# A change to a kernel

A Trainium2 kernel in raw Bass. Each change is traced through the code before it is run; then its result is given, and at the end why.

## The inputs

From the reference program:

~~~python
kernel_name = 'mk_conv_attn_hybrid_d2_conv_nhwc128_r2_56ab4b'
~~~

The reference program's inputs, by name, type and shape:

~~~text
x: float32 [2, 32, 32, 64]
L0_conv_w_qkv: float32 [64, 192]
L0_conv_b_qkv: float32 [192]
L0_conv_rpb: float32 [4, 13, 13]
L0_conv_w_proj: float32 [64, 64]
L0_conv_b_proj: float32 [64]
L1_attn_ln_weight: float32 [64]
L1_attn_ln_bias: float32 [64]
L1_ffn_ffn_w1: float32 [33, 19, 64, 256]
L1_ffn_ffn_b1: float32 [33, 19, 256]
L1_ffn_ffn_w2: float32 [33, 19, 256, 64]
L1_ffn_ffn_b2: float32 [33, 19, 64]
L1_ffn_wq: float32 [33, 19, 64, 64]
L1_ffn_wk: float32 [33, 19, 64, 64]
L1_ffn_wv: float32 [33, 19, 64, 64]
L1_ffn_wo: float32 [33, 19, 64, 64]
L1_ffn_attn_mask: bool [33, 19]
L1_ffn_ffn_mask: bool [33, 19]
~~~

## The kernel

This version passes the check below. Parts that the changes do not touch are left out, as marked.

~~~python
import concourse.bass as bass
from concourse import mybir
from concourse.alu_op_type import AluOpType as ALU
from contextlib import ExitStack
F32 = mybir.dt.float32
F32R = mybir.dt.float32r
I32 = mybir.dt.int32
U32 = mybir.dt.uint32
U8 = mybir.dt.uint8
ACT = mybir.ActivationFunctionType
AX = mybir.AxisListType
B, IMG, C = 2, 32, 64
N = IMG * IMG
NT = N // 128
NH, KW = 4, 7
HD = C // NH
RW = 2 * KW - 1
WIN = KW * IMG
OUTSIDE = 1.0e30
NB, NOPS = 33, 19
HID = 256
DEAD = 1000.0
FIRST, REST = {}, {}
# ... lines 24 to 31 left out
REC = {"w1": (0, HID), "w2": (HID, HID + 2 * C), "b1": (HID + 2 * C, HID + 2 * C + 2), "b2": (HID + 2 * C + 2, HID + 2 * C + 3)}
NREC = HID + 2 * C + 3
PAD = IMG
def laid_out(i):
# ... lines 36 to 39 left out
    def put(name, v):
        to, cols = (first, FIRST) if name in FIRST else (rest, REST)
        lo, hi = cols[name]
        to[:v.shape[0], lo:hi] = v.reshape(v.shape[0], hi - lo)
    def diagonal(w):
        w = w.reshape(C, -1, C)
        out = np.zeros((B, C, w.shape[1], B, C), np.float32)
        for b in range(B):
            out[b, :, :, b, :] = w
        return out.reshape(B * C, -1)
# ... lines 50 to 63 left out
    put("qkb", np.tile(i["L0_conv_b_qkv"][:2 * C].reshape(2, C).T, (B, 1)))
# ... lines 65 to 82 left out
def first_row(r):
    return min(max(r - KW // 2, 0), IMG - KW)
ROWS = 8
GROUPS = IMG // ROWS
LANES = ROWS * IMG
def slot(r, kr):
    return kr - r + (KW // 2 if r // ROWS < GROUPS - 1 else KW - 1)
SLOTS = max(slot(r, first_row(r) + KW - 1) for r in range(IMG)) + 1
def key_rows(g):
    for kr in range(IMG):
        qs = [q for q in range(ROWS * g, ROWS * g + ROWS) if first_row(q) <= kr < first_row(q) + KW]
        if qs:
            yield kr, qs[0], len(qs)
def build(nc, x_tok, x_chan, first, rest, rec, rpb, masks, wq, wk, wv, wo, out):
    ctx = ExitStack()
    with ctx:
        def sb(name, shape, dt=F32):
            return ctx.enter_context(nc.sbuf_tensor(name, shape, dt))
        def sem(name):
            return ctx.enter_context(nc.semaphore(name))
        sfirst = sb("sfirst", [128, FIRST["all"][1]])
        srest = sb("srest", [128, REST["all"][1]])
        def kc(name, rows=128):
            t, cols = (sfirst, FIRST) if name in FIRST else (srest, REST)
            lo, hi = cols[name]
            return t[0:rows, lo:hi]
        ident = kc("ident")
# ... lines 110 to 114 left out
        bias = sb("bias", [128, RW, IMG])
        gstat = sb("gstat", [128, 2, 6])
        gmv = sb("gmv", [128, 2])
        gtmp = sb("gtmp", [128, 6])
        qbm = sb("qbm", [128, B * NH])
        gnT = sb("gnT", [128, N])
        kT = sb("kT", [128, N])
# ... lines 122 to 133 left out
        t1 = sb("t1", [128, NT, B, C])
        cen = sb("cen", [128, NT, B, C])
        minus_half = sb("minus_half", [128, 1])
        bst = sb("bst", [128, NT * B, 6])
        mv = sb("mv", [128, NT * B, 2])
        sd = sb("sd", [128, 2, NT * B])
        rstd = sb("rstd", [128, NT * B])
        rs = sb("rs", [128, 4, NT * B])
        xh = sb("xh", [128, B, N], F32R)
        xl = sb("xl", [128, B, N], F32R)
        xa = sb("xa", [128, B, N], F32R)
        sim1 = sb("sim1", [128, NT * N])
        rsum = sb("rsum", [128, B * NT])
        rinv = sb("rinv", [128, B * NT])
# ... lines 148 to 167 left out
        dia = vbd[:, 0:NT, :, :].rearrange("p t b c -> p t (b c)")
# ... lines 169 to 172 left out
        t2 = flatp[:, 0:N].rearrange("p (t b c) -> p t b c", **tokens)
# ... lines 174 to 180 left out
        H = att[:, :]
        xn2 = sim1[:, 0:2 * NT * B * C].rearrange("p (t b w) -> p t b w", t=NT, b=B)
# ... lines 183 to 185 left out
        PS = ctx.enter_context(nc.psum_tensor("PS", [128, 8 * 512], F32))
        def bank(i, n=1):
            return PS[:, 512 * i:512 * (i + n)]
# ... lines 189 to 193 left out
        pe_nT, pe_sim, pe_rB, pe_u, pe_y = sem("pe_nT"), sem("pe_sim"), sem("pe_rB"), sem("pe_u"), sem("pe_y")
        pe_hT, pe_row, pe_z, pe_h, pe_oT = sem("pe_hT"), sem("pe_row"), sem("pe_z"), sem("pe_h"), sem("pe_oT")
        pe_aqkv, pe_asc, pe_atr, pe_ao, pe_ay = sem("pe_aqkv"), sem("pe_asc"), sem("pe_atr"), sem("pe_ao"), sem("pe_ay")
        chain, dve_zero, dve_rs = sem("chain"), sem("dve_zero"), sem("dve_rs")
# ... lines 198 to 201 left out
        dve_ve0, dve_ve1, dve_xn, dve_xa, dve_dia, dve_r, dve_xc, dve_y, dve_h0 = (
            sem("dve_ve0"), sem("dve_ve1"), sem("dve_xn"), sem("dve_xa"), sem("dve_dia"), sem("dve_r"), sem("dve_xc"),
            sem("dve_y"), sem("dve_h0"))
        h_ready, decided, w_live, dve_z, dve_o = sem("h_ready"), sem("decided"), sem("w_live"), sem("dve_z"), sem("dve_o")
        dve_aqkv, dve_amx, dve_apn, dve_apt, dve_ao = (sem("dve_aqkv"), sem("dve_amx"), sem("dve_apn"), sem("dve_apt"),
                                                       sem("dve_ao"))
        act_sd, act_q, act_k, act_p, act_rb = sem("act_sd"), sem("act_q"), sem("act_k"), sem("act_p"), sem("act_rb")
        act_sqrt, act_xh, act_e, act_f, act_us = (sem("act_sqrt"), sem("act_xh"), sem("act_e"),
                                                          sem("act_f"), sem("act_us"))
        act_z, act_ap = sem("act_z"), sem("act_ap")
        pool_xb, pool_d, pool_xn, pool_t1b, pool_t2, pool_h0 = sem("pool_xb"), sem("pool_d"), sem("pool_xn"), sem("pool_t1b"), sem("pool_t2"), sem("pool_h0")
        pool_links, act_v = sem("pool_links"), sem("act_v")
        aw_v = [w.rearrange("s o c d -> (s o) c d") for w in (wq, wk, wv, wo)]
        NQ = 2
        HALF = N // NQ
        def pending(eng, reg):
            k = eng.snap(reg, min_val=0, max_val=4 * NB - 1)
            return k
        def hold(eng, s, value):
            eng.wait_ge(s, value)
            eng.sem_inc(held, 1)
        block = ctx.enter_context(nc.Block())
        @block.sync
        def _(sp):
            sp.dma_start(xchan[:, :], x_chan).then_inc(d_x, 16)
            sp.dma_start(sfirst[:, :], first).then_inc(d_first, 16)
            for h in range(NH):
                src = bass.AP(rpb.tensor, rpb.offset + h * (RW * RW + 2 * PAD) + PAD + (KW - 1) - (IMG - 1),
                              [[1, IMG], [RW, RW], [1, IMG]])
                sp.dma_start(rawbias[IMG * h:IMG * h + IMG, :, :], src).then_inc(d_rpb, 16)
            sp.dma_start(srest[:, :], rest).then_inc(d_rest, 16)
            sp.dma_start(xtok[:, :, :, :], x_tok).then_inc(d_xtok, 16)
            sp.dma_start(m8[:, :, :], masks).then_inc(d_mask, 16)
            n = sp.alloc_register("sp_n")
            nf = sp.alloc_register("sp_nf")
            na = sp.alloc_register("sp_na")
            for r in (n, nf, na):
                sp.reg_mov(r, 0)
            key = sp.alloc_register("sp_key")
            sp.wait_ge(decided, 1)
            sp.reg_load(key, ctl[0:1, 0:1])
            with sp.While(lambda: sp.snap(key) < 4 * NB):
                k = pending(sp, key)
                op = sp.value_load(ix8[0:1, 0:1], min_val=0, max_val=NOPS - 1)
                row = sp.snap((k // 4) * NOPS + op, min_val=0, max_val=NB * NOPS - 1)
                with sp.If(k % 2 == 1):
                    sp.wait_ge(pe_ay, sp.snap(na) * NQ + 1)
                    for i in range(4):
                        for b in range(B):
                            sp.dma_start(aw[C * b:C * b + C, i, b, :],
                                         aw_v[i][bass.ds(row, 1), :, :].rearrange("u c d -> (u c) d")).then_inc(d_aw, 16)
                    sp.reg_add(na, na, 1)
                with sp.If((k // 2) % 2 == 1):
                    sp.wait_ge(w_live, sp.snap(nf) + 1)
                    sp.dma_start(stage[:, :], rec[bass.ds(row, 1), :, :].rearrange("u p w -> (u p) w")).then_inc(d_w, 16)
                    sp.reg_add(nf, nf, 1)
                sp.reg_add(n, n, 1)
                hold(sp, decided, sp.snap(n) + 1)
                sp.reg_load(key, ctl[0:1, 0:1])
            for j in range(NQ):
                sp.wait_ge(dve_o, j + 1)
                sp.dma_start(out[:, 4 * j:4 * j + 4, :, :], cen[:, 4 * j:4 * j + 4, :, :]).then_inc(d_out, 16)
            sp.wait_ge(d_out, 16 * NQ)
        @block.gpsimd
        def _(pool):
            made = [0]
            def then(ins):
                made[0] += 1
                ins.then_inc(pool_links, 1)
                pool.wait_ge(pool_links, made[0])
            nc.gpsimd.memset(qbd[C:2 * C, :, 0, :, :], 0.0).then_inc(zeroed, 1)
            pool.wait_ge(zeroed, 1)
            nc.gpsimd.memset(vbd[:, :, :, :], 0.0).then_inc(zeroed, 1)
            pool.wait_ge(zeroed, 2)
            nc.gpsimd.memset(w1z[:, :, :], 0.0)
            nc.gpsimd.memset(aw[:, :, :, :], 0.0)
# ... lines 278 to 280 left out
            pool.sem_inc(zeroed, 1)
            pool.wait_ge(d_xtok, 16)
            pool.wait_ge(dve_brow, 1)
            nc.gpsimd.tensor_tensor(xtok[:, :, :, :].rearrange("p t b c -> p (t b) c"),
                                    xtok[:, :, :, :].rearrange("p t b c -> p (t b) c"),
                                    brow[:, :].unsqueeze(1).broadcast_to([128, NT * B, C]), ALU.add).then_inc(pool_xb, 1)
            def diagonals(g):
                pool.wait_ge(dve_ri, g + 1)
                if g >= 2:
                    pool.wait_ge(pe_rb, g - 1)
                for b in range(B):
                    ins = nc.gpsimd.tensor_tensor(
                        dinv[:, g % 2, b, :, :],
                        kc("eye32").unsqueeze(1).broadcast_to([128, ROWS, IMG]),
                        prinv[:, ROWS * g:ROWS * g + ROWS, b].unsqueeze(2).broadcast_to([128, ROWS, IMG]), ALU.mult)
                ins.then_inc(pool_d, 1)
            def norm1(g):
                cols = slice(4 * g, 4 * g + 4)
                pool.wait_ge(dve_rs, g + 1)
                then(nc.gpsimd.tensor_tensor(rs[:, 2:4, cols], rs[:, 0:2, cols],
                                             minus_half[:, 0:1].unsqueeze(2).broadcast_to([128, 2, 4]), ALU.pow))
                wide = [128, 4, C]
                flat = "p t b c -> p (t b) c"
                then(nc.gpsimd.tensor_tensor(cen[:, 2 * g:2 * g + 2, :, :].rearrange(flat), t1[:, 2 * g:2 * g + 2, :, :].rearrange(flat),
                                             mv[:, cols, 0].unsqueeze(2).broadcast_to(wide), ALU.subtract))
                nc.gpsimd.tensor_tensor(a[:, 2 * g:2 * g + 2, :, :].rearrange(flat), cen[:, 2 * g:2 * g + 2, :, :].rearrange(flat),
                                        rs[:, 2, cols].unsqueeze(2).broadcast_to(wide), ALU.mult)
                twice = [128, 4, 2, C]
                nc.gpsimd.tensor_tensor(xn2[:, 2 * g:2 * g + 2, :, :].rearrange("p t b (k c) -> p (t b) k c", k=2),
                                        cen[:, 2 * g:2 * g + 2, :, :].rearrange(flat).unsqueeze(2).broadcast_to(twice),
                                        rs[:, 3, cols].unsqueeze(2).unsqueeze(3).broadcast_to(twice), ALU.mult)
                pool.drain()
                pool.sem_inc(pool_xn, 1)
            diagonals(0)
# ... lines 315 to 321 left out
            nc.gpsimd.tensor_tensor(t1b[:, :, :, :].rearrange("p t b c -> p (t b) c"), t1[:, :, :, :].rearrange("p t b c -> p (t b) c"),
                                    kc("lnb").unsqueeze(1).broadcast_to([128, NT * B, C]), ALU.add).then_inc(pool_t1b, 1)
            wide = [128, NT // 2, C]
            def half(j):
                return slice(4 * j, 4 * j + 4), slice(4 * B * j, 4 * B * j + 4 * B, B)
            def inverse_root(n, cols):
                pool.wait_ge(dve_ve0, n)
                then(nc.gpsimd.tensor_tensor(rstd[:, cols], sd[:, 0, cols], minus_half[:, 0:1].broadcast_to([128, NT // 2]), ALU.pow))
            for j in range(NQ):
# ... lines 331 to 335 left out
                then(nc.gpsimd.tensor_tensor(of, of, kc("lnw").unsqueeze(1).broadcast_to(wide), ALU.mult))
                nc.gpsimd.tensor_tensor(t2[:, t, 0, :], of, t1b[:, t, 0, :], ALU.add).then_inc(pool_t2, 1)
            for j in range(NQ):
                t, cols = half(j)
                inverse_root(NQ + j + 1, cols)
                pool.wait_ge(pool_t2, j + 1)
                of = y[:, t, 0, :]
                then(nc.gpsimd.tensor_tensor(of, t2[:, t, 0, :], mv[:, cols, 0].unsqueeze(2).broadcast_to(wide), ALU.subtract))
                nc.gpsimd.tensor_tensor(xn[:, t, 0, :], of, rstd[:, cols].unsqueeze(2).broadcast_to(wide), ALU.mult).then_inc(pool_h0, 1)
        @block.tensor
        def _(pe):
# ... lines 347 to 349 left out
            nc.tensor.matmul(bank(2)[:, 0:1], kc("pairavg"), gmv[:, 0:1], start=True, stop=True).then_inc(pe_avg, 1)
            pe.wait_ge(dve_avg, 2)
            nc.tensor.matmul(bank(2)[:, 1:2], kc("pairavg"), gtmp[:, 1:2], start=True, stop=True).then_inc(pe_avg, 1)
# ... lines 353 to 359 left out
            def values(r):
                for h in range(NH):
                    ins = nc.tensor.matmul(bank(0, 2)[IMG * h:IMG * h + IMG, IMG * r:IMG * r + IMG],
                                           gnT[:, IMG * r:IMG * r + IMG],
                                           wqkv[:, 2, :].rearrange("p (b c) -> p b c", b=B)[:, :, HD * h:HD * h + HD],
                                           start=True, stop=True)
                if r % 16 == 15:
                    ins.then_inc(pe_v, 1)
            RING = (2, 3, 7)
            def scores(r):
                if r >= len(RING):
                    pe.wait_ge(dve_s, B * (r - len(RING) + 1))
                elif r == 2:
                    pe.wait_ge(act_k, 2)
                for b in range(B):
                    ins = nc.tensor.matmul(bank(RING[r % 3])[:, 256 * b:256 * b + WIN],
                                           qbd[:, r, b, :, :].rearrange("p h w -> p (h w)"),
                                           kT[:, IMG * first_row(r):IMG * first_row(r) + WIN],
                                           start=True, stop=True)
                ins.then_inc(pe_s, 1)
            def norms(g):
                pe.wait_ge(pool_d, g + 1)
                if g >= 1:
                    pe.wait_ge(dve_t1, g)
                    pe.wait_ge(act_rb, g)
                for b in range(B):
                    ins = nc.tensor.matmul(bank(6)[C * b:C * b + C, 0:LANES], kc("vmask")[:, 0:C],
                                           dinv[:, g % 2, b, :, :].rearrange("p r w -> p (r w)"), start=True, stop=True)
                ins.then_inc(pe_rb, 1)
            def weighted(g):
                pieces = list(key_rows(g))
                flat = probT[:, g % 2, :, :, :].rearrange("p r b w -> p (r b w)")
                for n, (kr, q, nq) in enumerate(pieces):
                    q0 = q - ROWS * g
                    for b in range(B):
                        base = (q0 * B + b) * SLOTS * IMG + slot(q, kr) * IMG
                        rhs = bass.AP(flat.tensor, flat.offset + base, [flat.ap[0], [(B * SLOTS - 1) * IMG, nq], [1, IMG]])
                        ins = nc.tensor.matmul(bank(4 + g % 2)[C * b:C * b + C, IMG * q0:IMG * (q0 + nq)],
                                               vbd[:, kr, b, :], rhs, start=n == 0, stop=n == len(pieces) - 1,
                                               skip_group_check=True)
                    if n == len(pieces) - 1:
                        ins.then_inc(pe_pv, 1)
                    yield
            def project(g):
                pe.wait_ge(dve_att, g + 1)
                pe.wait_ge(act_rb, g + 1)
                for t in (2 * g, 2 * g + 1):
                    ins = nc.tensor.matmul(bank(6)[:, LANES + 128 * (t % 2):LANES + 128 * (t % 2) + 128],
                                           att[:, 128 * t:128 * t + 128], wpr, start=True, stop=True)
                ins.then_inc(pe_pr, 1)
            def normal_tokens(j):
                pe.wait_ge(pool_xn, 2 * j + 2)
                for b in range(B):
                    for t in range(4 * j, 4 * j + 4):
                        to = bank(b) if j == 0 else bank(7 - b)
                        ins = nc.tensor.transpose(to[:, 128 * (t % 4):128 * (t % 4) + 128], xn2[:, t, b, :], ident)
                    ins.then_inc(pe_nT, 1)
            pe.wait_ge(d_rest, 16)
            nc.tensor.matmul(bank(3)[:, 0:C], kc("vb", C).broadcast_to([C, 128]), wpr[0:C, 0:C],
                             start=True, stop=True).then_inc(pe_vb, 1)
            for r in range(IMG // 2):
                values(r)
# ... lines 422 to 426 left out
            for r in range(IMG):
# ... lines 428 to 439 left out
                if rg == 3 and g >= 1:
                    for _ in work:
                        pass
                    pe.wait_ge(dve_t, 4 * g)
                    pe.wait_ge(act_v, min(g, 2))
                    if g == 1:
                        pe.wait_ge(act_q, 2)
# ... lines 447 to 455 left out
            for _ in work:
                pass
            project(GROUPS - 2)
            pe.wait_ge(dve_t, 4 * GROUPS)
            for _ in weighted(GROUPS - 1):
                pass
            norms(GROUPS - 1)
            normal_tokens(0)
            project(GROUPS - 1)
            pe.wait_ge(dve_t1, GROUPS)
            normal_tokens(1)
            def similarities(b, m):
                i = NT * b + m
                if m == 0:
                    pe.wait_ge(dve_xa, B + b + 1)
                if i >= 2:
                    pe.wait_ge(act_e, i - 1)
                for part, lhs in enumerate((xh, xl)):
                    for j in range(NQ):
                        ins = nc.tensor.matmul(bank(2 + 2 * (i % 2) + j), lhs[:, b, 128 * m:128 * m + 128],
                                               xa[:, b, HALF * j:HALF * j + HALF], start=part == 0, stop=part == 1)
                ins.then_inc(pe_sim, 1)
            def row_norms(b):
                pe.wait_ge(dve_dia, b + 1)
                if b == 1:
                    pe.wait_ge(act_e, B * NT)
                for j in range(NQ):
                    ins = nc.tensor.matmul(bank(2 * b + j), kc("ones"), dia[:, 4 * j:4 * j + 4, :].rearrange("p t n -> p (t n)"),
                                           start=True, stop=True)
                ins.then_inc(pe_rB, 1)
            def gathered(b, m, halves):
                i = NT * b + m
                pe.wait_ge(dve_r, i + 1)
                pe.wait_ge(act_f, i + 1)
                pe.wait_ge(dve_xc, i + 1)
                for j in halves:
                    cols = slice(HALF * j, HALF * j + HALF)
                    row, col = (rr[:, m % 4, cols], ff[:, m % 4, cols]) if b == 0 else (
                        sim1[:, N * m + HALF * j:N * m + HALF * j + HALF], big[:, N * m + HALF * j:N * m + HALF * j + HALF])
                    to = bank(6 - 2 * b + j)
                    nc.tensor.matmul(to[0:C, :], a[:, m, b, :], row, start=m == 0, stop=m == NT - 1)
                    ins = nc.tensor.matmul(to[C:2 * C, :], xc[:, b, m, :], col, start=m == 0, stop=m == NT - 1)
                if b == 0 or m == NT - 1:
                    ins.then_inc(pe_u, 1)
            def to_tokens(b, j, to):
                pe.wait_ge(act_us, NQ * b + j + 1)
                for t in range(4 * j, 4 * j + 4):
                    ins = nc.tensor.matmul(to[:, C * t:C * t + C], us[:, b, 128 * t:128 * t + 128], kc("fold"),
                                           start=True, stop=True)
                ins.then_inc(pe_y, 1)
            for m in range(NT):
                similarities(0, m)
            for m in range(4):
                similarities(1, m)
            row_norms(0)
            pe.wait_ge(dve_xa, 2 * B)
            for m in range(NT):
                if m == 0:
                    similarities(1, 4)
                if m < 3:
                    similarities(1, m + 5)
                gathered(0, m, range(NQ))
                if m == 4:
                    row_norms(1)
            pe.wait_ge(dve_r, NT)
            order = [(0, 0), (0, 1), (1, 0), (0, 2), (0, 3), (1, 1), (0, 4), (0, 5), (1, 2), (0, 6), (0, 7)]
            for j, m in order:
                gathered(1, m, (j,))
                if (j, m) == (0, 1):
                    for half in range(NQ):
                        to_tokens(0, half, bank(0))
            for m in range(3, NT):
# ... lines 528 to 538 left out
            def decide_row(count):
                pe.wait_ge(h_ready, count)
                nc.tensor.transpose(bank(1)[0:1, 0:C], H[0:C, 0:1], ident[0:C, 0:C]).then_inc(pe_row, 1)
            n, nf, na, hv = (pe.alloc_register(f"pe_{s}") for s in ("n", "nf", "na", "hv"))
            for r in (n, nf, na):
# ... lines 544 to 548 left out
            with pe.While(lambda: pe.snap(key) < 4 * NB):
# ... lines 550 to 591 left out
                with pe.If((k // 2) % 2 == 1):
# ... lines 593 to 595 left out
                    for j in range(NQ):
                        pe.wait_ge(h_ready, have + (j - 1))
                        for b in range(B):
                            for mc in range(2):
                                nc.tensor.matmul(bank(4 * j + 2 * b + mc), w1z[:, b, 128 * mc:128 * mc + 128],
                                                 H[:, HALF * j:HALF * j + HALF], start=True, stop=True).then_inc(pe_z, 1)
                            if (j, b) == (1, 0):
                                hold(pe, h_ready, have + 1)
                                decide_row(1)
                        pe.wait_ge(act_z, done * 6 + 4 * j + 2)
                        if j == 0:
                            pe.wait_ge(dve_z, done * 2 + 2)
# ... lines 608 to 624 left out
        @block.scalar
        def _(act):
            act.wait_ge(d_first, 16)
            nc.scalar.activation(gtmp[:, 5:6], kc("pairavg")[:, 0:1], ACT.Sqrt)
            act.wait_ge(dve_var, 1)
            nc.scalar.activation(gtmp[:, 3:4], gtmp[:, 2:3], ACT.Sqrt).then_inc(act_sd, 1)
            act.wait_ge(dve_qb, 1)
            def queries(j, h):
                rows = slice(IMG // 2 * j, IMG // 2 * (j + 1))
                ins = nc.scalar.activation(qbd[0:C, rows, 0, h, :], bank(4 + j)[0:C, :].rearrange("p (r w) -> p r w", w=IMG),
                                           ACT.Identity, scale=kc("qmask", C)[:, h:h + 1], bias=qbm[0:C, h:h + 1])
                if h == NH - 1:
                    ins.then_inc(act_q, 1)
            def values(c, h):
                if h == 0:
                    act.wait_ge(pe_v, c + 1)
                if (c, h) == (0, 0):
                    act.wait_ge(zeroed, 2)
                part = slice(IMG * h, IMG * h + IMG)
                ins = nc.scalar.activation(vbd[part, 16 * c:16 * c + 16, :, HD * h:HD * h + HD],
                                           bank(c)[part, :].rearrange("p (r b d) -> p r b d", b=B, d=HD), ACT.Copy)
                if h == NH - 1:
                    ins.then_inc(act_v, 1)
            def divisors(g):
                act.wait_ge(pe_rb, g + 1)
                if g >= 2:
                    act.wait_ge(dve_att, g - 1)
                nc.scalar.activation(rbs[:, g % 2, :], bank(6)[:, 0:LANES], ACT.Copy).then_inc(act_rb, 1)
            def high(n):
                act.wait_ge(pe_nT, n + 1)
                j, b = n // B, n % B
                nc.scalar.activation(xh[:, b, HALF * j:HALF * j + HALF], bank(b) if j == 0 else bank(7 - b),
                                     ACT.Copy).then_inc(act_xh, 1)
            act.wait_ge(pe_q, 1)
            for h in range(NH):
                queries(0, h)
# ... lines 661 to 680 left out
            for b in range(B):
                high(b)
            divisors(GROUPS - 1)
            for b in range(B):
                high(B + b)
            def expsim(b, m):
                i = NT * b + m
                act.wait_ge(pe_sim, i + 1)
                nc.scalar.activation(sims[b][:, N * m:N * m + N], bank(2 + 2 * (i % 2), 2), ACT.Exp, scale=2.0,
                                     accum_out=rsum[:, i:i + 1]).then_inc(act_e, 1)
            def expcol(b, m):
                i = NT * b + m
                act.wait_ge(dve_r, i + 1)
                if b == 0:
                    if m >= 4:
                        act.wait_ge(pe_u, m - 3)
                    to, of = ff[:, m % 4, :], rr[:, m % 4, :]
                else:
                    to, of = big[:, N * m:N * m + N], sim1[:, N * m:N * m + N]
                nc.scalar.activation(to, of, ACT.Exp, accum_out=csum[:, i:i + 1]).then_inc(act_f, 1)
            def take_sums(b, j):
                act.wait_ge(pe_u, NT if b == 0 else NT + j + 1)
                nc.scalar.activation(us[:, b, HALF * j:HALF * j + HALF], bank(6 - 2 * b + j), ACT.Copy).then_inc(act_us, 1)
            def root(n, j):
                act.wait_ge(dve_ve1, n + 1)
                cols = slice(4 * B * j + 1, 4 * B * j + 4 * B, B)
                nc.scalar.activation(sd[:, 1, cols], sd[:, 0, cols], ACT.Sqrt).then_inc(act_sqrt, 1)
            for m in range(NT):
                expsim(0, m)
            for m in range(4):
                expsim(1, m)
            for m in range(NT):
                expcol(0, m)
                if m < 4:
                    expsim(1, m + 4)
            for m in range(NT):
                expcol(1, m)
                if m == 0:
                    for j in range(NQ):
                        take_sums(0, j)
            nc.scalar.activation(gtmp[:, 5:6], kc("ones")[:, 0:1], ACT.Sqrt)
            take_sums(1, 0)
            root(0, 0)
            take_sums(1, 1)
# ... lines 725 to 733 left out
            with act.While(lambda: act.snap(key) < 4 * NB):
                k = pending(act, key)
                with act.If(k % 2 == 1):
                    done = act.snap(na)
                    for u in range(B * NT):
                        act.wait_ge(dve_amx, done * (B * NT) + u + 1)
                        nc.scalar.activation(ap_, bank(0, 2), ACT.Exp, scale=C ** -0.5, bias=am_stat[:, 1:2],
                                             accum_out=am_stat[:, 2:3]).then_inc(act_ap, 1)
                    act.reg_add(na, na, 1)
                with act.If((k // 2) % 2 == 1):
                    done = act.snap(nf)
                    act.wait_ge(w_live, done + 2)
                    for j in range(NQ):
                        for b, mc in ((0, 0), (0, 1), (1, 0), (1, 1))[:2 * j + 2]:
                            act.wait_ge(pe_z, done * 8 + 4 * j + 2 * b + mc + 1)
                            nc.scalar.activation(z[:, j, b, mc, :], bank(4 * j + 2 * b + mc), ACT.Relu,
                                                 bias=b1l[:, mc:mc + 1]).then_inc(act_z, 1)
                    act.reg_add(nf, nf, 1)
                act.reg_add(n, n, 1)
# ... lines 753 to 755 left out
        def _(dve):
            links = [0]
            def link(ins):
                links[0] += 1
                ins.then_inc(chain, 1)
                dve.wait_ge(chain, links[0])
# ... lines 762 to 788 left out
            def queries(j, h):
                rows = slice(IMG // 2 * j, IMG // 2 * (j + 1))
                if h == 0:
                    dve.wait_ge(pe_q, j + 1)
                ins = v.tensor_scalar(qbd[C:2 * C, rows, 1, h, :],
                                      bank(4 + j)[C:2 * C, :].rearrange("p (r w) -> p r w", w=IMG),
                                      qkb[C:2 * C, 0:1], kc("qmask")[C:2 * C, NH + h:NH + h + 1], ALU.add, ALU.mult)
                if h == NH - 1:
                    ins.then_inc(dve_q, 1)
# ... lines 798 to 802 left out
            def shifted_scores(i):
                r = i // B
                d = first_row(r) - r + KW - 1
                dve.wait_ge(pe_s, r + 1)
                if i >= 4:
                    dve.wait_ge(act_p, i - 3)
                v.tensor_tensor_reduce(out=sneg[:, i % 4, :],
                                       in0=bank((2, 3, 7)[r % 3])[:, 256 * (i % B):256 * (i % B) + WIN],
                                       in1=bias[:, d:d + KW, :].rearrange("p d k -> p (d k)"), scale=1.0, scalar=3.0e38,
                                       op0=ALU.add, op1=ALU.min, accum_out=nmax[:, i:i + 1]).then_inc(dve_s, 1)
# ... lines 813 to 830 left out
            def normalise(g):
                dve.wait_ge(pe_pv, g + 1)
                dve.wait_ge(act_rb, g + 1)
                v.tensor_tensor(att[:, LANES * g:LANES * g + LANES], bank(4 + g % 2)[:, 0:LANES], rbs[:, g % 2, :],
                                ALU.mult).then_inc(dve_att, 1)
            def residual(g):
                dve.wait_ge(pe_pr, g + 1)
                dve.wait_ge(pool_xb, 1)
                v.tensor_tensor(t1[:, 2 * g:2 * g + 2, :, :].rearrange("p t b c -> p (t b c)"),
                                bank(6)[:, LANES:LANES + 2 * 128],
                                xtok[:, 2 * g:2 * g + 2, :, :].rearrange("p t b c -> p (t b c)"), ALU.add).then_inc(dve_t1, 1)
            def token_stats(src, cols):
                for t, b in cols:
                    ins = v.bn_stats(bst[:, B * t + b, :], src[:, t, b, :])
                link(ins)
                for t, b in cols:
                    ins = v.bn_aggr(mv[:, B * t + b, :], bst[:, B * t + b, :])
                link(ins)
            def norm1_stats(g):
                dve.wait_ge(dve_t1, g + 1)
                token_stats(t1, [(t, b) for t in (2 * g, 2 * g + 1) for b in range(B)])
                cols = slice(4 * g, 4 * g + 4)
                link(v.tensor_scalar(rs[:, 0, cols], mv[:, cols, 1], 1e-5, None, ALU.add))
                link(v.tensor_scalar(rs[:, 1, cols], rs[:, 0, cols], 1e-24, None, ALU.mult))
                v.scalar_tensor_tensor(rs[:, 1, cols], mv[:, cols, 1], float(C), rs[:, 1, cols], ALU.mult, ALU.max)
                dve.drain()
                dve.sem_inc(dve_rs, 1)
            def low(n):
                j, b = n // B, n % B
                dve.wait_ge(act_xh, n + 1)
                src, cols = bank(b) if j == 0 else bank(7 - b), slice(HALF * j, HALF * j + HALF)
                link(v.tensor_tensor(xl[:, b, cols], src, xh[:, b, cols].bitcast(F32), ALU.subtract))
                v.tensor_copy(xa[0:C, b, cols], xh[0:C, b, cols].bitcast(F32))
                v.tensor_copy(xa[C:2 * C, b, cols], xl[C:2 * C, b, cols].bitcast(F32)).then_inc(dve_xa, 1)
            for i in range(B * IMG):
                shifted_scores(i)
# ... lines 867 to 884 left out
            normalise(GROUPS - 1)
            residual(GROUPS - 1)
            norm1_stats(GROUPS - 1)
            for b in range(B):
                low(B + b)
            dve.wait_ge(d_mask, 16)
            dve.wait_ge(zeroed, 3)
# ... lines 892 to 894 left out
            link(v.tensor_tensor(mf[0:1, 0, :], mf[0:1, 0, :], mf[0:1, 1, :], ALU.add))
            link(v.tensor_tensor(code[:, :].rearrange("u (o s) -> u s o", s=NB), mf[0:1, 0, :].rearrange("u (s o) -> u s o", o=NOPS),
                                 kc("step4", 1).unsqueeze(2).broadcast_to([1, NB, NOPS]), ALU.add))
            def inverse_sums(b):
                dve.wait_ge(act_e, NT * (b + 1))
                if b:
                    dve.wait_ge(pe_rB, b)
                link(v.reciprocal(rinv[:, NT * b:NT * b + NT], rsum[:, NT * b:NT * b + NT]))
                v.tensor_tensor(dia[:, :, :], ident.unsqueeze(1).broadcast_to([128, NT, 128]),
                                rinv[:, NT * b:NT * b + NT].unsqueeze(2).broadcast_to([128, NT, 128]),
                                ALU.mult).then_inc(dve_dia, 1)
            def rows(b, m):
                if b == 0 and m >= 4:
                    dve.wait_ge(pe_u, m - 3)
                of = sims[b][:, N * m:N * m + N]
                v.tensor_tensor(rr[:, m % 4, :] if b == 0 else of, of, bank(2 * b, 2), ALU.mult).then_inc(dve_r, 1)
            def columns(b, m):
                i = NT * b + m
                dve.wait_ge(act_f, i + 1)
                link(v.reciprocal(cinv[:, i:i + 1], csum[:, i:i + 1]))
                v.tensor_scalar(xc[:, b, m, :], a[:, m, b, :], cinv[:, i:i + 1], None, ALU.mult).then_inc(dve_xc, 1)
            inverse_sums(0)
            dve.wait_ge(pool_xn, GROUPS)
            dve.wait_ge(pe_rB, 1)
            for m in range(NT):
                rows(0, m)
                if m:
                    columns(0, m - 1)
                if m == 5:
                    inverse_sums(1)
            columns(0, NT - 1)
            def keep(b, tiles, of):
                n = len(tiles)
                t = slice(tiles[0], tiles[0] + n)
                link(v.scalar_tensor_tensor(y[:, t, b, :], of[:, C * t.start:C * t.stop].rearrange("p (t c) -> p t c", c=C), -0.1,
                                            a[:, t, b, :], ALU.mult, ALU.add))
            def variances(src, b, tiles, eps, signal):
                token_stats(src, [(t, b) for t in tiles])
                cols = slice(B * tiles[0] + b, B * tiles[-1] + b + 1, B)
                v.tensor_scalar(sd[:, 0, cols], mv[:, cols, 1], eps, None, ALU.add).then_inc(signal, 1)
            def half(j):
                return range(4 * j, 4 * j + 4)
            dve.wait_ge(pe_rB, 2)
            for m in range(NT):
                rows(1, m)
                if m:
                    columns(1, m - 1)
                if m in (3, 4):
                    dve.wait_ge(pe_y, NQ)
                    keep(0, half(m - 3), bank(0))
                    variances(y, 0, half(m - 3), 1e-6, dve_ve0)
                if m in (6, 7):
                    dve.wait_ge(pool_t2, m - 5)
                    variances(t2, 0, half(m - 6), 1e-5, dve_ve0)
            columns(1, NT - 1)
            def normed(j, of, n):
                tiles = half(j)
                cols = slice(4 * B * j + 1, 4 * B * j + 4 * B, B)
                dve.wait_ge(pe_y, NQ + j + 1)
                keep(1, tiles, of)
                variances(y, 1, tiles, 1e-6, dve_ve1)
                dve.wait_ge(act_sqrt, n)
                link(v.reciprocal(rstd[:, cols], sd[:, 1, cols]))
                for t in tiles:
                    ins = v.scalar_tensor_tensor(y[:, t, 1, :], y[:, t, 1, :], mv[:, B * t + 1, 0:1], kc("lnw"), ALU.subtract, ALU.mult)
                link(ins)
                for t in tiles:
                    ins = v.scalar_tensor_tensor(t2[:, t, 1, :], y[:, t, 1, :], rstd[:, B * t + 1:B * t + 2], t1b[:, t, 1, :],
                                                 ALU.mult, ALU.add)
                link(ins)
                variances(t2, 1, tiles, 1e-5, dve_ve1)
                dve.wait_ge(act_sqrt, n + 1)
                link(v.reciprocal(rstd[:, cols], sd[:, 1, cols]))
                for t in tiles:
                    ins = v.tensor_scalar(xn[:, t, 1, :], t2[:, t, 1, :], mv[:, B * t + 1, 0:1], rstd[:, B * t + 1:B * t + 2],
                                          ALU.subtract, ALU.mult)
                ins.then_inc(dve_h0, 1)
# ... lines 972 to 1054 left out
def kernel(**inputs):
# ... lines 1056 to 1061 left out
    for name, v in laid_out({k: _np.asarray(v) for k, v in inputs.items()}).items():
        v = _np.ascontiguousarray(v)
        arrays[f"in_{name}_dram"] = v
        args.append(nc.dram_tensor(f"in_{name}_dram", v.shape, _mybir.dt.from_np(v.dtype), kind="ExternalInput").ap())
    args.append(nc.dram_tensor("out_dram", (128, NT, B, C), F32, kind="ExternalOutput").ap())
# ... lines 1067 to 1070 left out
~~~

## The check

Each version is built for the chip and then run in the instruction-level simulator with its race detector on. The run must end, and the outputs must be finite and agree with the reference within bounds. A version can fail by a data race, a semaphore race, a deadlock, NaN or inf, wrong values, a read of memory that it has not written, or a refusal by the build. The simulator fills memory that was never written with NaN and refuses most reads of bytes that still belong to an earlier tile. The race detector takes semaphore waits and drains, with what follows from them, as order. Queue order serves between TensorE's matmuls and transposes, except in the row-tile case below; on another engine it does not order a compute instruction's write after an earlier compute instruction's read, whatever the distance. It also counts as data races, when nothing orders them, two engines on one PSUM bank and 32-partition quadrant, reads included; two matmuls from different row tiles of one tiling mode into one bank and quadrant; and two Pool instructions in which different Q7 cores both read or both write the same 16 partitions, the cores being counted from each operand's start partition. A wait on an engine's compute instruction covers its earlier compute instructions. Most reads of SBUF or PSUM bytes last written under another tensor's name are refused, padding included.

## Change 1, to the kernel above

~~~diff
--- before.py
+++ after.py
@@ -115,7 +115,8 @@
         bias = sb("bias", [128, RW, IMG])
         gstat = sb("gstat", [128, 2, 6])
         gmv = sb("gmv", [128, 2])
-        gtmp = sb("gtmp", [128, 6])
+        gtmp = sb("gtmp", [128, 5])
+        warm = sb("warm", [128, 4])
         qbm = sb("qbm", [128, B * NH])
         gnT = sb("gnT", [128, N])
         kT = sb("kT", [128, N])
@@ -206,9 +207,9 @@
         dve_aqkv, dve_amx, dve_apn, dve_apt, dve_ao = (sem("dve_aqkv"), sem("dve_amx"), sem("dve_apn"), sem("dve_apt"),
                                                        sem("dve_ao"))
         act_sd, act_q, act_k, act_p, act_rb = sem("act_sd"), sem("act_q"), sem("act_k"), sem("act_p"), sem("act_rb")
-        act_sqrt, act_xh, act_e, act_f, act_us = (sem("act_sqrt"), sem("act_xh"), sem("act_e"),
+        act_sqrt, act_xh, act_xa, act_e, act_f, act_us = (sem("act_sqrt"), sem("act_xh"), sem("act_xa"), sem("act_e"),
                                                           sem("act_f"), sem("act_us"))
-        act_z, act_ap = sem("act_z"), sem("act_ap")
+        act_z, act_ap, act_root = sem("act_z"), sem("act_ap"), sem("act_root")
         pool_xb, pool_d, pool_xn, pool_t1b, pool_t2, pool_h0 = sem("pool_xb"), sem("pool_d"), sem("pool_xn"), sem("pool_t1b"), sem("pool_t2"), sem("pool_h0")
         pool_links, act_v = sem("pool_links"), sem("act_v")
         aw_v = [w.rearrange("s o c d -> (s o) c d") for w in (wq, wk, wv, wo)]
@@ -296,19 +297,24 @@
                 ins.then_inc(pool_d, 1)
             def norm1(g):
                 cols = slice(4 * g, 4 * g + 4)
+                last = g == GROUPS - 1
                 pool.wait_ge(dve_rs, g + 1)
-                then(nc.gpsimd.tensor_tensor(rs[:, 2:4, cols], rs[:, 0:2, cols],
-                                             minus_half[:, 0:1].unsqueeze(2).broadcast_to([128, 2, 4]), ALU.pow))
+                if not last:
+                    then(nc.gpsimd.tensor_tensor(rs[:, 2:4, cols], rs[:, 0:2, cols],
+                                                 minus_half[:, 0:1].unsqueeze(2).broadcast_to([128, 2, 4]), ALU.pow))
+                else:
+                    pool.wait_ge(dve_xn, 1)
                 wide = [128, 4, C]
                 flat = "p t b c -> p (t b) c"
                 then(nc.gpsimd.tensor_tensor(cen[:, 2 * g:2 * g + 2, :, :].rearrange(flat), t1[:, 2 * g:2 * g + 2, :, :].rearrange(flat),
                                              mv[:, cols, 0].unsqueeze(2).broadcast_to(wide), ALU.subtract))
                 nc.gpsimd.tensor_tensor(a[:, 2 * g:2 * g + 2, :, :].rearrange(flat), cen[:, 2 * g:2 * g + 2, :, :].rearrange(flat),
                                         rs[:, 2, cols].unsqueeze(2).broadcast_to(wide), ALU.mult)
-                twice = [128, 4, 2, C]
-                nc.gpsimd.tensor_tensor(xn2[:, 2 * g:2 * g + 2, :, :].rearrange("p t b (k c) -> p (t b) k c", k=2),
-                                        cen[:, 2 * g:2 * g + 2, :, :].rearrange(flat).unsqueeze(2).broadcast_to(twice),
-                                        rs[:, 3, cols].unsqueeze(2).unsqueeze(3).broadcast_to(twice), ALU.mult)
+                if not last:
+                    twice = [128, 4, 2, C]
+                    nc.gpsimd.tensor_tensor(xn2[:, 2 * g:2 * g + 2, :, :].rearrange("p t b (k c) -> p (t b) k c", k=2),
+                                            cen[:, 2 * g:2 * g + 2, :, :].rearrange(flat).unsqueeze(2).broadcast_to(twice),
+                                            rs[:, 3, cols].unsqueeze(2).unsqueeze(3).broadcast_to(twice), ALU.mult)
                 pool.drain()
                 pool.sem_inc(pool_xn, 1)
             diagonals(0)
@@ -408,7 +414,11 @@
                                            att[:, 128 * t:128 * t + 128], wpr, start=True, stop=True)
                 ins.then_inc(pe_pr, 1)
             def normal_tokens(j):
-                pe.wait_ge(pool_xn, 2 * j + 2)
+                if j == 0:
+                    pe.wait_ge(pool_xn, 2)
+                else:
+                    pe.wait_ge(pool_xn, 3)
+                    pe.wait_ge(dve_xn, 1)
                 for b in range(B):
                     for t in range(4 * j, 4 * j + 4):
                         to = bank(b) if j == 0 else bank(7 - b)
@@ -456,11 +466,12 @@
             for _ in work:
                 pass
             project(GROUPS - 2)
+            pe.wait_ge(act_v, 2)
+            normal_tokens(0)
             pe.wait_ge(dve_t, 4 * GROUPS)
-            for _ in weighted(GROUPS - 1):
-                pass
-            norms(GROUPS - 1)
-            normal_tokens(0)
+            for n, _ in enumerate(weighted(GROUPS - 1)):
+                if n == 6:
+                    norms(GROUPS - 1)
             project(GROUPS - 1)
             pe.wait_ge(dve_t1, GROUPS)
             normal_tokens(1)
@@ -468,6 +479,7 @@
                 i = NT * b + m
                 if m == 0:
                     pe.wait_ge(dve_xa, B + b + 1)
+                    pe.wait_ge(act_xa, B + b + 1)
                 if i >= 2:
                     pe.wait_ge(act_e, i - 1)
                 for part, lhs in enumerate((xh, xl)):
@@ -475,14 +487,12 @@
                         ins = nc.tensor.matmul(bank(2 + 2 * (i % 2) + j), lhs[:, b, 128 * m:128 * m + 128],
                                                xa[:, b, HALF * j:HALF * j + HALF], start=part == 0, stop=part == 1)
                 ins.then_inc(pe_sim, 1)
-            def row_norms(b):
-                pe.wait_ge(dve_dia, b + 1)
+            def row_norms(b, j):
+                pe.wait_ge(dve_dia, NQ * b + j + 1)
                 if b == 1:
                     pe.wait_ge(act_e, B * NT)
-                for j in range(NQ):
-                    ins = nc.tensor.matmul(bank(2 * b + j), kc("ones"), dia[:, 4 * j:4 * j + 4, :].rearrange("p t n -> p (t n)"),
-                                           start=True, stop=True)
-                ins.then_inc(pe_rB, 1)
+                nc.tensor.matmul(bank(2 * b + j), kc("ones"), dia[:, 4 * j:4 * j + 4, :].rearrange("p t n -> p (t n)"),
+                                 start=True, stop=True).then_inc(pe_rB, 1)
             def gathered(b, m, halves):
                 i = NT * b + m
                 pe.wait_ge(dve_r, i + 1)
@@ -505,23 +515,25 @@
                 ins.then_inc(pe_y, 1)
             for m in range(NT):
                 similarities(0, m)
-            for m in range(4):
+            pe.wait_ge(dve_xa, 2 * B)
+            row_norms(0, 0)
+            for m in range(3):
                 similarities(1, m)
-            row_norms(0)
-            pe.wait_ge(dve_xa, 2 * B)
+            row_norms(0, 1)
             for m in range(NT):
                 if m == 0:
-                    similarities(1, 4)
-                if m < 3:
-                    similarities(1, m + 5)
+                    similarities(1, 3)
+                if m < 4:
+                    similarities(1, m + 4)
                 gathered(0, m, range(NQ))
                 if m == 4:
-                    row_norms(1)
+                    for j in range(NQ):
+                        row_norms(1, j)
             pe.wait_ge(dve_r, NT)
             order = [(0, 0), (0, 1), (1, 0), (0, 2), (0, 3), (1, 1), (0, 4), (0, 5), (1, 2), (0, 6), (0, 7)]
             for j, m in order:
                 gathered(1, m, (j,))
-                if (j, m) == (0, 1):
+                if (j, m) == (0, 3):
                     for half in range(NQ):
                         to_tokens(0, half, bank(0))
             for m in range(3, NT):
@@ -625,7 +637,9 @@
         @block.scalar
         def _(act):
             act.wait_ge(d_first, 16)
-            nc.scalar.activation(gtmp[:, 5:6], kc("pairavg")[:, 0:1], ACT.Sqrt)
+            def have_table(n, f):
+                nc.scalar.activation(warm[:, n:n + 1], kc("pairavg")[:, 0:1], f)
+            have_table(0, ACT.Sqrt)
             act.wait_ge(dve_var, 1)
             nc.scalar.activation(gtmp[:, 3:4], gtmp[:, 2:3], ACT.Sqrt).then_inc(act_sd, 1)
             act.wait_ge(dve_qb, 1)
@@ -653,8 +667,10 @@
             def high(n):
                 act.wait_ge(pe_nT, n + 1)
                 j, b = n // B, n % B
-                nc.scalar.activation(xh[:, b, HALF * j:HALF * j + HALF], bank(b) if j == 0 else bank(7 - b),
-                                     ACT.Copy).then_inc(act_xh, 1)
+                of, cols = bank(b) if j == 0 else bank(7 - b), slice(HALF * j, HALF * j + HALF)
+                nc.scalar.activation(xh[:, b, cols], of, ACT.Copy).then_inc(act_xh, 1)
+                act.wait_ge(act_xh, n + 1)
+                nc.scalar.activation(xa[0:C, b, cols], xh[0:C, b, cols].bitcast(F32), ACT.Copy).then_inc(act_xa, 1)
             act.wait_ge(pe_q, 1)
             for h in range(NH):
                 queries(0, h)
@@ -681,6 +697,11 @@
             for b in range(B):
                 high(b)
             divisors(GROUPS - 1)
+            have_table(1, ACT.Sqrt)
+            act.wait_ge(dve_rs, GROUPS)
+            cols = slice(NT * B - 4, NT * B)
+            nc.scalar.activation(rs[:, 2:4, cols], rs[:, 0:2, cols], ACT.Sqrt).then_inc(act_root, 1)
+            have_table(2, ACT.Exp)
             for b in range(B):
                 high(B + b)
             def expsim(b, m):
@@ -707,18 +728,18 @@
                 nc.scalar.activation(sd[:, 1, cols], sd[:, 0, cols], ACT.Sqrt).then_inc(act_sqrt, 1)
             for m in range(NT):
                 expsim(0, m)
-            for m in range(4):
+            for m in range(3):
                 expsim(1, m)
             for m in range(NT):
                 expcol(0, m)
-                if m < 4:
-                    expsim(1, m + 4)
+                if m < 5:
+                    expsim(1, m + 3)
             for m in range(NT):
                 expcol(1, m)
-                if m == 0:
+                if m == 2:
                     for j in range(NQ):
                         take_sums(0, j)
-            nc.scalar.activation(gtmp[:, 5:6], kc("ones")[:, 0:1], ACT.Sqrt)
+            have_table(3, ACT.Sqrt)
             take_sums(1, 0)
             root(0, 0)
             take_sums(1, 1)
@@ -860,7 +881,6 @@
                 dve.wait_ge(act_xh, n + 1)
                 src, cols = bank(b) if j == 0 else bank(7 - b), slice(HALF * j, HALF * j + HALF)
                 link(v.tensor_tensor(xl[:, b, cols], src, xh[:, b, cols].bitcast(F32), ALU.subtract))
-                v.tensor_copy(xa[0:C, b, cols], xh[0:C, b, cols].bitcast(F32))
                 v.tensor_copy(xa[C:2 * C, b, cols], xl[C:2 * C, b, cols].bitcast(F32)).then_inc(dve_xa, 1)
             for i in range(B * IMG):
                 shifted_scores(i)
@@ -885,6 +905,16 @@
             normalise(GROUPS - 1)
             residual(GROUPS - 1)
             norm1_stats(GROUPS - 1)
+            last = slice(NT * B - 4, NT * B)
+            dve.wait_ge(act_root, 1)
+            link(v.reciprocal(rs[:, 2:4, last], rs[:, 2:4, last]))
+            for t in (NT - 2, NT - 1):
+                for b in range(B):
+                    k = B * t + b
+                    ins = v.tensor_scalar(xn2[:, t, b, :].rearrange("p (k c) -> p k c", k=2),
+                                          t1[:, t, b, :].unsqueeze(1).broadcast_to([128, 2, C]),
+                                          mv[:, k, 0:1], rs[:, 3, k:k + 1], ALU.subtract, ALU.mult)
+            ins.then_inc(dve_xn, 1)
             for b in range(B):
                 low(B + b)
             dve.wait_ge(d_mask, 16)
@@ -895,14 +925,14 @@
             link(v.tensor_tensor(mf[0:1, 0, :], mf[0:1, 0, :], mf[0:1, 1, :], ALU.add))
             link(v.tensor_tensor(code[:, :].rearrange("u (o s) -> u s o", s=NB), mf[0:1, 0, :].rearrange("u (s o) -> u s o", o=NOPS),
                                  kc("step4", 1).unsqueeze(2).broadcast_to([1, NB, NOPS]), ALU.add))
-            def inverse_sums(b):
-                dve.wait_ge(act_e, NT * (b + 1))
+            def inverse_sums(b, j):
+                dve.wait_ge(act_e, NT * b + 4 * j + 4)
                 if b:
-                    dve.wait_ge(pe_rB, b)
-                link(v.reciprocal(rinv[:, NT * b:NT * b + NT], rsum[:, NT * b:NT * b + NT]))
-                v.tensor_tensor(dia[:, :, :], ident.unsqueeze(1).broadcast_to([128, NT, 128]),
-                                rinv[:, NT * b:NT * b + NT].unsqueeze(2).broadcast_to([128, NT, 128]),
-                                ALU.mult).then_inc(dve_dia, 1)
+                    dve.wait_ge(pe_rB, NQ * b)
+                at = slice(NT * b + 4 * j, NT * b + 4 * j + 4)
+                link(v.reciprocal(rinv[:, at], rsum[:, at]))
+                v.tensor_tensor(dia[:, 4 * j:4 * j + 4, :], ident.unsqueeze(1).broadcast_to([128, 4, 128]),
+                                rinv[:, at].unsqueeze(2).broadcast_to([128, 4, 128]), ALU.mult).then_inc(dve_dia, 1)
             def rows(b, m):
                 if b == 0 and m >= 4:
                     dve.wait_ge(pe_u, m - 3)
@@ -913,15 +943,17 @@
                 dve.wait_ge(act_f, i + 1)
                 link(v.reciprocal(cinv[:, i:i + 1], csum[:, i:i + 1]))
                 v.tensor_scalar(xc[:, b, m, :], a[:, m, b, :], cinv[:, i:i + 1], None, ALU.mult).then_inc(dve_xc, 1)
-            inverse_sums(0)
+            for j in range(NQ):
+                inverse_sums(0, j)
             dve.wait_ge(pool_xn, GROUPS)
-            dve.wait_ge(pe_rB, 1)
+            dve.wait_ge(pe_rB, NQ)
             for m in range(NT):
                 rows(0, m)
                 if m:
                     columns(0, m - 1)
                 if m == 5:
-                    inverse_sums(1)
+                    for j in range(NQ):
+                        inverse_sums(1, j)
             columns(0, NT - 1)
             def keep(b, tiles, of):
                 n = len(tiles)
@@ -934,19 +966,19 @@
                 v.tensor_scalar(sd[:, 0, cols], mv[:, cols, 1], eps, None, ALU.add).then_inc(signal, 1)
             def half(j):
                 return range(4 * j, 4 * j + 4)
-            dve.wait_ge(pe_rB, 2)
+            dve.wait_ge(pe_rB, 2 * NQ)
             for m in range(NT):
                 rows(1, m)
                 if m:
                     columns(1, m - 1)
-                if m in (3, 4):
+                if m in (4, 5):
                     dve.wait_ge(pe_y, NQ)
-                    keep(0, half(m - 3), bank(0))
-                    variances(y, 0, half(m - 3), 1e-6, dve_ve0)
-                if m in (6, 7):
-                    dve.wait_ge(pool_t2, m - 5)
-                    variances(t2, 0, half(m - 6), 1e-5, dve_ve0)
+                    keep(0, half(m - 4), bank(0))
+                    variances(y, 0, half(m - 4), 1e-6, dve_ve0)
             columns(1, NT - 1)
+            for j in range(NQ):
+                dve.wait_ge(pool_t2, j + 1)
+                variances(t2, 0, half(j), 1e-5, dve_ve0)
             def normed(j, of, n):
                 tiles = half(j)
                 cols = slice(4 * B * j + 1, 4 * B * j + 4 * B, B)
~~~

### Trace

1. Hunks in order. Constants: NT = 8, B = 2, NQ = 2, GROUPS = 4, HALF = 512.
- `gtmp` shrinks to 5 columns; new `warm` [128, 4].
- New semaphores `act_xa`, `act_root`.
- Pool `norm1(3)`: no `pow`, no `xn2` write, waits `dve_xn` 1.
- PE `normal_tokens(1)` waits `pool_xn` 3 and `dve_xn` 1.
- PE: `normal_tokens(0)` (banks 0, 1) moves ahead of `weighted(3)` behind `act_v` 2; `norms(3)` (bank 6) moves inside `weighted(3)`.
- `similarities` waits `act_xa`; `row_norms` is split per j, so `pe_rB` and `dve_dia` count to 4.
- PE order: `row_norms(0, 0)` earlier, similarities shifted, `to_tokens(0, ·)` after (0, 3).
- ACT: `have_table` writes `warm`; `high` writes `xa[0:C]`; Sqrt on `rs[:, 2:4, 12:16]`; `expsim` shifted; `take_sums(0)` at m = 2.
- DVE: drops the `xa[0:C]` copy; adds a reciprocal and `xn2` tiles 6, 7; splits `inverse_sums`; moves `keep` and `variances`.

2. `gtmp` and `warm`. Both printed uses of `gtmp[:, 5:6]` are replaced; `have_table` n = 0..3 writes four separate columns of `warm`, never read. It reads `pairavg` after `d_first` 16. Lines 661-680, 725-733 and 762-788 are left out.

3. Last-group norm. DVE `norm1_stats(3)` writes `rs[:, 0:2, 12:16]`, drains, `dve_rs` = 4. ACT waits `dve_rs` 4, takes Sqrt into `rs[:, 2:4, 12:16]`, `act_root` = 1. DVE waits, does a linked reciprocal: 1/sqrt equals pow -0.5. The `tensor_scalar` for k = 12..15 has two fp32 pointer scalars, the same dtype, and computes (t1 - mean) * rs[3], the old `cen * rs[3]`. `t1` is ordered by `dve_t1` 4, `mv` by links. Pool reads `rs[:, 2]` after `dve_xn` 1, which covers the reciprocal. `dve_xn` has no other printed increment. PE `normal_tokens(1)` reads tiles 4, 5 (`pool_xn` 3, which is `norm1(2)`) and 6, 7 (`dve_xn`): all four are covered. Is there a cycle? ACT `divisors(3)` gives `act_rb` 4 before the wait on `dve_rs` 4, so `normalise(3)`, `project(3)`, `residual(3)` can proceed. `pe_nT` 3 follows `dve_xn`, and ACT `high(2)` follows the Sqrt. No cycle.

4. `normal_tokens(0)` earlier. Banks 0 and 1 were last read by ACT `values`, closed by `act_v` 2. `pool_xn` 2 needs `dve_rs` 2, from `project(1)`, earlier on PE than `project(GROUPS - 2)`. `xn2` lies in `sim1`; other aliases of those bytes sit in left-out lines. Whether `dve_t` 16 sits behind `low(0)` on DVE is left out, but `pe_nT` now comes earlier, which cannot add a cycle.

5. `norms(3)` at n == 6. Group 3 has queries 24..31, `first_row` 21..25, key rows 21..31: 11 pieces, so n = 6 occurs. It writes bank 6 with `start=True`; the open group is in bank 4 + 3 % 2 = 5, whose bits are untouched. Its waits (`pool_d` 4, `dve_t1` 3, `act_rb` 3) stay. They now precede `pe_pv` 4, but they depend on `project(2)`, `divisors(2)` and `pe_rb` 2, none on `pe_pv` 4 in the printed lines.

6. `xa`. ACT copies `xh[0:C]` after its own `act_xh` n + 1 wait. DVE writes `xa[C:2C]`: disjoint partitions. A ScalarE Copy into an F32R tile is the form of the line above it. PE waits `act_xa` 3 at (0, 0), 4 at (1, 0): `high(0)`, `high(2)` are b = 0; `high(1)`, `high(3)` are b = 1. The counts fit. DVE `low` reads the bank after `act_xh`; ACT's second copy reads SBUF only, so no bank is shared.

7. Similarities against `expsim`. PE order: i = 0..7, rn(0,0), i = 8, 9, 10, rn(0,1), 11, 12, g0, 13, g1, 14, g2, 15, g3, g4, rn(1,·). ACT order: e0..e10, c0, e11, c1, e12, c2, e13, c3, e14, c4, e15, c5...
- rn(0,0) needs `dve_dia` 1, `act_e` 4. rn(0,1) needs `act_e` 8. Both are reachable; `pe_rB` = 2 frees `rows(0, 0)`.
- i = 11 needs `act_e` 10, i = 12 needs 11 (e10): both before c0.
- g0 needs `act_f` 1 and `dve_xc` 1; `columns(0, 0)` follows `rows(0, 1)`, with no PE wait.
- i = 13 needs `act_e` 12 (e11, after c0); i = 14 needs e12, after c1; i = 15 needs e13, after c2.
- c4 needs `pe_u` 1 and `dve_r` 5 (`pe_u` 1): g0 is done. e15 follows c4, giving `act_e` 16.
- g4 needs `dve_xc` 5, after `rows(0, 5)` (`pe_u` 2), and `columns(0, 4)` precedes `inverse_sums(1, ·)`. Then `act_e` 12 and 16, `pe_rB` 2 hold, `dve_dia` = 3, 4, and rn(1,·) run. The chain completes.

8. Banks and `dia`. rn(0,0) writes bank 0 after `dve_xa` 4, which covers `low(0)`, `low(1)` and through `act_xh` the ACT reads of banks 0, 1. The same wait frees banks 6, 7 for g0. Banks 2, 3 for rn(1,·) are closed by `act_e` 16. `dia` halves: rn(0,0) reads tiles 0..3 while DVE writes 4..7, disjoint. The b = 1 writes wait `pe_rB` 2. The first write of `dia` over `vbd` follows `act_e` 4, which follows `pe_sim` and so `weighted(3)`. `expsim(1, ·)` overwrites `sim1`, after the transposes through `pe_sim`; Pool no longer writes `xn2` late. `rinv` columns are split the same way as `rsum`.

9. Batch 1 phase. `rows(1, m)` waits `pe_rB` 4 and needs nothing else. ACT c'0..c'2, then `take_sums(0, j)` with `pe_u` 8, reading banks 6, 7. PE: (0,0), (0,1), (1,0), (0,2), (0,3) write banks 4, 5; (0,3) needs `dve_xc` 12, from `columns(1, 3)` at m = 4, which precedes `wait_ge(pe_y, NQ)`. `act_f` 12 comes after `take_sums`. `to_tokens` writes bank 0 after `dve_r` 8, the last read of banks 0, 1 by `rows(0, 7)`. `pe_y` = 2, and `keep(0, ·)` runs at m = 4, 5. `rows` reads banks 2, 3, `keep` bank 0; no other printed engine touches bank 0 then. Lines 528-538 hold the later `to_tokens(1, j, to)` banks and waits and are left out. `keep(0, half(1))` now sits before `dve_r` 15 and `dve_xc` 14, and `gathered(1, 7)` waits `dve_r` 16, so any PE write after it follows both `keep` reads.

10. `dve_ve0` order. Increments are still y half 0, y half 1, t2 half 0, t2 half 1. Pool `inverse_root` sees the same counts. The t2 variances wait `pool_t2` j + 1, which needs `dve_ve0` 1, 2, given at m = 4, 5. They overwrite `mv` and `sd[:, 0]` even columns that Pool read before `pool_t2`. `dve_xc` 16 precedes these waits, so PE is not held. `normed` uses odd columns.

11. `a` readers. `dve.wait_ge(pool_xn, GROUPS)` stays before `columns`; PE `gathered` inherits it through `dve_xc`. The sizes of these tensors together grow by 12 bytes per partition; two semaphores are added and that total cannot be formed from the printed lines.

12. Weighing. No printed line shows an unordered access, a stuck wait or a changed value. The riskiest new access is rn(0,0) writing bank 0 early, closed by `pe.wait_ge(dve_xa, 2 * B)`; next is Pool reading `rs[:, 2]`, closed by `pool.wait_ge(dve_xn, 1)`. The remaining risk lies in aliases and orders in left-out lines. The forecast is a pass.

Verdict before the run: it passes the check (chance of passing: 77 in 100).

### Result

The version passed the check.

## Why change 1 passed

A near version failed with a data race:

~~~text
PsumBankConflict: PSUM bank conflict (core 0): DVE READ(PS) and the earlier Activation READ(PS) both use PSUM bank 0, partitions 0-31, and nothing orders them: the earlier instruction is Activation instruction #89 and engine DVE is only synchronized with Activation instructions through #88.
Prior Instruction I-1655 : ACT Activation out=[dt.float32r@xa_set:[[2048, 64], [1, 512]]] in=[dt.float32@PS_set:[[4096, 64], [1, 512]], 0, 1, 0] func=ActivationFunctionType.Copy  update:S[act_xa]++1
[cut]
~~~

From that version to this one:

~~~diff
--- before.py
+++ after.py
@@ -116,5 +116,6 @@
         gstat = sb("gstat", [128, 2, 6])
         gmv = sb("gmv", [128, 2])
-        gtmp = sb("gtmp", [128, 6])
+        gtmp = sb("gtmp", [128, 5])
+        warm = sb("warm", [128, 4])
         qbm = sb("qbm", [128, B * NH])
         gnT = sb("gnT", [128, N])
@@ -637,5 +638,7 @@
         def _(act):
             act.wait_ge(d_first, 16)
-            nc.scalar.activation(gtmp[:, 5:6], kc("pairavg")[:, 0:1], ACT.Sqrt)
+            def have_table(n, f):
+                nc.scalar.activation(warm[:, n:n + 1], kc("pairavg")[:, 0:1], f)
+            have_table(0, ACT.Sqrt)
             act.wait_ge(dve_var, 1)
             nc.scalar.activation(gtmp[:, 3:4], gtmp[:, 2:3], ACT.Sqrt).then_inc(act_sd, 1)
@@ -667,5 +670,6 @@
                 of, cols = bank(b) if j == 0 else bank(7 - b), slice(HALF * j, HALF * j + HALF)
                 nc.scalar.activation(xh[:, b, cols], of, ACT.Copy).then_inc(act_xh, 1)
-                nc.scalar.activation(xa[0:C, b, cols], of[0:C, :], ACT.Copy).then_inc(act_xa, 1)
+                act.wait_ge(act_xh, n + 1)
+                nc.scalar.activation(xa[0:C, b, cols], xh[0:C, b, cols].bitcast(F32), ACT.Copy).then_inc(act_xa, 1)
             act.wait_ge(pe_q, 1)
             for h in range(NH):
@@ -694,10 +698,9 @@
                 high(b)
             divisors(GROUPS - 1)
-            table = nc.scalar.activation
-            table(gtmp[:, 5:6], kc("ones")[:, 0:1], ACT.Sqrt)
+            have_table(1, ACT.Sqrt)
             act.wait_ge(dve_rs, GROUPS)
             cols = slice(NT * B - 4, NT * B)
             nc.scalar.activation(rs[:, 2:4, cols], rs[:, 0:2, cols], ACT.Sqrt).then_inc(act_root, 1)
-            table(gtmp[:, 5:6], kc("ones")[:, 0:1], ACT.Exp)
+            have_table(2, ACT.Exp)
             for b in range(B):
                 high(B + b)
@@ -737,5 +740,5 @@
                     for j in range(NQ):
                         take_sums(0, j)
-            nc.scalar.activation(gtmp[:, 5:6], kc("ones")[:, 0:1], ACT.Sqrt)
+            have_table(3, ACT.Sqrt)
             take_sums(1, 0)
             root(0, 0)
~~~

The easiest place to break was the copy into `xa[0:C, b, cols]`, which this change moves from DVE `low` to ScalarE `high`. DVE `low(n)` waits only on `act_xh` n + 1 and then reads the PSUM bank through `src`. A later ScalarE read of that bank is therefore unordered against it unless some other wait comes between, as `pe_u` does for `take_sums` on banks 6 and 7.

The near version copied from `of[0:C, :]`. For n = 0 that is bank 0, partitions 0-63. The message names this copy: `out=xa`, `in=PS`, `update:S[act_xa]++1`, instruction #89, while DVE is synchronized only through #88, likely the `xh` copy. The DVE read is likely the subtract in `low(0)`.

The deciding rule is in the message and in the Trainium skill, "PSUM — Partial Sum Buffer": two engines on one bank and 32-partition quadrant collide, read against read included, and colliding readers mostly get wrong data. The two agree.

This version reads `xh[0:C, b, cols].bitcast(F32)` from SBUF, so within `high` ScalarE's last access to the bank is the instruction that increments `act_xh`. The new read follows ScalarE's own write, and `act.wait_ge(act_xh, n + 1)` orders it; a version without that wait was not run. In the earlier kernel DVE itself made this copy from `xh`, after the same `act_xh` wait. The pass is a simulator result; the chip was not run.

The trace in hindsight. The forecast was right. Step 6 decided it: "ACT's second copy reads SBUF only, so no bank is shared", together with the `act_xh` n + 1 wait. Step 12 ranked rn(0,0) and the `rs[:, 2]` read as riskiest, while the near run points at the `xa` copy. Steps 2, 4, 9 and 11 rested on left-out lines: other `gtmp[:, 5]` uses, aliases of `sim1`, the place of `dve_t` 16, the later `to_tokens(1, ·)` banks, and the semaphore total. The pass settles these for the build and the simulator only.

To carry over. When a copy moves to an engine that already reads a PSUM bank and signals another engine to read it, check that the signalling instruction is that engine's last access to the bank until another wait orders the next one, since two readers on one bank and quadrant collide. If the copy reads the engine's own SBUF output instead, check for a wait that covers the writing instruction, or an explicit drain between the two.
